# Causal masking of attention scores on VectorE: two per-bank multiplies merged into one two-bank multiply, with its place in the interleaved schedule

A Trainium2 kernel in raw Bass, reviewed for correctness before it was run.

## The reference

~~~python
import numpy as np
import jax
import jax.numpy as jnp
def _softmax(x, axis=-1):
    return jax.nn.softmax(x, axis=axis)
def _gelu(x):
    return jax.nn.gelu(x, approximate=True)
def _silu(x):
    return jax.nn.silu(x)
def _sigmoid(x):
    return jax.nn.sigmoid(x)
def _layernorm(x, axis=-1, eps=1e-05):
    m = jnp.mean(x, axis=axis, keepdims=True)
    v = jnp.var(x, axis=axis, keepdims=True)
    return (x - m) / jnp.sqrt(v + eps)
def _scatter_add(tgt, idx, src, axis=0):
    return tgt.at[idx].add(src)
def _segment_sum(src, seg, n):
    return jax.ops.segment_sum(src, seg, n)
kernel_name = 'mk_lm_tower_d1_tok_ids512_r4_e95f8c'
def setup_inputs(seed: int=0):
    np.random.seed(seed)
    _w = jnp.asarray
    def _rec_inputs():
        import jax
        import jax.numpy as jnp
        _rk = jax.random.key(seed)
        x = jax.random.randint(jax.random.fold_in(_rk, 1), (32, 512), 0, 64, jnp.int32)
        return x
    x = _rec_inputs()
    def _L0_tok_setup():
        import jax, jax.numpy as jnp
        import numpy as np
        B, S, H = (8, 2048, 128)
        VOCAB = 25000
        NGRAM_NS = (3, 4, 5, 6, 7, 8)
        def _ngram_hash(bytes_seq, n, vocab):
            b, s = bytes_seq.shape
            L = s - n + 1
            ngrams = jnp.stack([bytes_seq[:, j:j + L] for j in range(n)], axis=-1)
            weights = jnp.power(jnp.float32(256.0), jnp.arange(n, dtype=jnp.float32))
            hash_values = jnp.sum(ngrams.astype(jnp.float32) * weights, axis=-1)
            return (hash_values % vocab).astype(jnp.int32)
        key = jax.random.key(seed)
        ks = jax.random.split(key, 6)
        bytes_input = jax.random.randint(ks[0], (B, S), 0, 64, dtype=jnp.int32)
        byte_emb = jax.random.normal(ks[1], (64, H), dtype=jnp.float32) * 0.02
        ngram_emb = jax.random.normal(ks[2], (6, VOCAB, H), dtype=jnp.float32) * 0.02
        ngram_gates = jnp.ones((6,), dtype=jnp.float32)
        lim = 1.0 / np.sqrt(2 * H)
        W_enc = jax.random.uniform(ks[3], (H, 2 * H), dtype=jnp.float32, minval=-lim, maxval=lim)
        b_enc = jax.random.uniform(ks[4], (H,), dtype=jnp.float32, minval=-lim, maxval=lim)
        return {'bytes_input': bytes_input, 'byte_emb': byte_emb, 'ngram_emb': ngram_emb, 'ngram_gates': ngram_gates, 'W_enc': W_enc, 'b_enc': b_enc}
    _L0_tok_all = _L0_tok_setup()
    _L0_tok_in = {k: v for k, v in _L0_tok_all.items() if k in ('byte_emb', 'ngram_emb', 'ngram_gates', 'W_enc', 'b_enc')}
    del _L0_tok_all
    def _L0_attn_setup():
        import jax, jax.numpy as jnp
        import numpy as np
        H, HEADS, LAYERS = (128, 4, 3)
        HD = H // HEADS
        FFN = 4 * H
        B, S = (4, 512)
        EPS = 1e-05
        SCALE_BASE = 512.0
        GAMMAS = (1.0 - np.exp(np.linspace(np.log(1.0 / 32.0), np.log(1.0 / 512.0), HEADS))).astype(np.float32)
        def _xpos(x, downscale):
            L, d = (x.shape[-2], x.shape[-1])
            half = d // 2
            s = (jnp.arange(half, dtype=jnp.float32) + 0.4 * d) / (1.4 * d)
            pos = jnp.arange(L, dtype=jnp.float32)
            scale = s[None, :] ** (pos[:, None] / SCALE_BASE)
            inv_freq = 1.0 / 10000.0 ** (jnp.arange(half, dtype=jnp.float32) / half)
            ang = pos[:, None] * inv_freq[None, :]
            if downscale:
                scale = 1.0 / scale
            sin_s = jnp.repeat(jnp.sin(ang) * scale, 2, axis=-1)
            cos_s = jnp.repeat(jnp.cos(ang) * scale, 2, axis=-1)
            x1, x2 = (x[..., 0::2], x[..., 1::2])
            rot = jnp.stack([-x2, x1], axis=-1).reshape(x.shape)
            return x * cos_s + rot * sin_s
        def _layernorm(x, w, b):
            m = x.mean(-1, keepdims=True)
            v = ((x - m) ** 2).mean(-1, keepdims=True)
            return (x - m) / jnp.sqrt(v + EPS) * w + b
        def _decay_mask(L):
            n = jnp.arange(L)
            nm = n[:, None] - n[None, :]
            g = jnp.asarray(GAMMAS)
            return jnp.where((nm >= 0)[None], g[:, None, None] ** jnp.maximum(nm, 0)[None], 0.0)
        def _msr(X, WQ, WK, WV, WG, WO, gnw, gnb, D):
            Q = _xpos(jnp.einsum('bsh,nhd->bnsd', X, WQ), False)
            K = _xpos(jnp.einsum('bsh,nhd->bnsd', X, WK), True)
            V = jnp.einsum('bsh,nhd->bnsd', X, WV)
            A = jnp.einsum('bnsd,bntd->bnst', Q, K) * D[None]
            Y = jnp.einsum('bnst,bntd->bnsd', A, V)
            Y = jnp.transpose(Y, (0, 2, 1, 3))
            m = Y.mean(-1, keepdims=True)
            v = ((Y - m) ** 2).mean(-1, keepdims=True)
            Yn = ((Y - m) / jnp.sqrt(v + EPS)).reshape(X.shape[0], X.shape[1], H) * gnw + gnb
            G = X @ WG
            return G * jax.nn.sigmoid(G) * Yn @ WO
        def _reference_tuple_inner(X, WQ, WK, WV, WG, WO, gn_w, gn_b, ln1_w, ln1_b, ln2_w, ln2_b, ffn_w1, ffn_b1, ffn_w2, ffn_b2):
            D = _decay_mask(X.shape[1])
            for l in range(LAYERS):
                Y = _msr(_layernorm(X, ln1_w[l], ln1_b[l]), WQ[l], WK[l], WV[l], WG[l], WO[l], gn_w[l], gn_b[l], D) + X
                Hn = _layernorm(Y, ln2_w[l], ln2_b[l])
                X = jax.nn.gelu(Hn @ ffn_w1[l] + ffn_b1[l], approximate=False) @ ffn_w2[l] + ffn_b2[l] + Y
            return (X, jnp.einsum('bsh,bth->bst', X, X))
        key = jax.random.key(seed)
        ks = jax.random.split(key, 10)
        rn = lambda k, shape, sc: jax.random.normal(k, shape, jnp.float32) * sc
        return {'X': rn(ks[0], (B, S, H), 1.0), 'WQ': rn(ks[1], (LAYERS, HEADS, H, HD), 1.0 / H), 'WK': rn(ks[2], (LAYERS, HEADS, H, HD), 1.0 / H), 'WV': rn(ks[3], (LAYERS, HEADS, H, HD), 1.0 / H), 'WG': rn(ks[4], (LAYERS, H, H), 1.0 / H), 'WO': rn(ks[5], (LAYERS, H, H), 1.0 / H), 'gn_w': jnp.ones((LAYERS, H), jnp.float32), 'gn_b': jnp.zeros((LAYERS, H), jnp.float32), 'ln1_w': jnp.ones((LAYERS, H), jnp.float32), 'ln1_b': jnp.zeros((LAYERS, H), jnp.float32), 'ln2_w': jnp.ones((LAYERS, H), jnp.float32), 'ln2_b': jnp.zeros((LAYERS, H), jnp.float32), 'ffn_w1': rn(ks[6], (LAYERS, H, FFN), (2.0 / (H + FFN)) ** 0.5), 'ffn_b1': jnp.zeros((LAYERS, FFN), jnp.float32), 'ffn_w2': rn(ks[7], (LAYERS, FFN, H), (2.0 / (H + FFN)) ** 0.5), 'ffn_b2': jnp.zeros((LAYERS, H), jnp.float32)}
    _L0_attn_all = _L0_attn_setup()
    _L0_attn_in = {k: v for k, v in _L0_attn_all.items() if k in ('WQ', 'WK', 'WV', 'WG', 'WO', 'gn_w', 'gn_b', 'ln1_w', 'ln1_b', 'ln2_w', 'ln2_b', 'ffn_w1', 'ffn_b1', 'ffn_w2', 'ffn_b2')}
    del _L0_attn_all
    def _L0_ffn_setup():
        import jax, jax.numpy as jnp
        import numpy as np
        B, N, D, E = (8, 2048, 128, 8)
        H = 2 * D
        key = jax.random.key(seed)
        ks = jax.random.split(key, 7)
        s = 0.02
        return {'x': jax.random.normal(ks[0], (B, N, D), dtype=jnp.float32), 'W1': jax.random.normal(ks[1], (E, D, H), dtype=jnp.float32) * s, 'b1': jnp.zeros((E, H), dtype=jnp.float32), 'W2': jax.random.normal(ks[2], (E, H, D), dtype=jnp.float32) * s, 'b2': jnp.zeros((E, D), dtype=jnp.float32), 'Wg': jax.random.normal(ks[3], (D, E), dtype=jnp.float32) * s, 'bg': jnp.zeros((E,), dtype=jnp.float32)}
    _L0_ffn_all = _L0_ffn_setup()
    _L0_ffn_in = {k: v for k, v in _L0_ffn_all.items() if k in ('W1', 'b1', 'W2', 'b2', 'Wg', 'bg')}
    del _L0_ffn_all
    return {'x': x, 'L0_tok_byte_emb': _L0_tok_in['byte_emb'], 'L0_tok_ngram_emb': _L0_tok_in['ngram_emb'], 'L0_tok_ngram_gates': _L0_tok_in['ngram_gates'], 'L0_tok_W_enc': _L0_tok_in['W_enc'], 'L0_tok_b_enc': _L0_tok_in['b_enc'], 'L0_attn_WQ': _L0_attn_in['WQ'], 'L0_attn_WK': _L0_attn_in['WK'], 'L0_attn_WV': _L0_attn_in['WV'], 'L0_attn_WG': _L0_attn_in['WG'], 'L0_attn_WO': _L0_attn_in['WO'], 'L0_attn_gn_w': _L0_attn_in['gn_w'], 'L0_attn_gn_b': _L0_attn_in['gn_b'], 'L0_attn_ln1_w': _L0_attn_in['ln1_w'], 'L0_attn_ln1_b': _L0_attn_in['ln1_b'], 'L0_attn_ln2_w': _L0_attn_in['ln2_w'], 'L0_attn_ln2_b': _L0_attn_in['ln2_b'], 'L0_attn_ffn_w1': _L0_attn_in['ffn_w1'], 'L0_attn_ffn_b1': _L0_attn_in['ffn_b1'], 'L0_attn_ffn_w2': _L0_attn_in['ffn_w2'], 'L0_attn_ffn_b2': _L0_attn_in['ffn_b2'], 'L0_ffn_W1': _L0_ffn_in['W1'], 'L0_ffn_b1': _L0_ffn_in['b1'], 'L0_ffn_W2': _L0_ffn_in['W2'], 'L0_ffn_b2': _L0_ffn_in['b2'], 'L0_ffn_Wg': _L0_ffn_in['Wg'], 'L0_ffn_bg': _L0_ffn_in['bg']}
def reference(x, L0_tok_byte_emb, L0_tok_ngram_emb, L0_tok_ngram_gates, L0_tok_W_enc, L0_tok_b_enc, L0_attn_WQ, L0_attn_WK, L0_attn_WV, L0_attn_WG, L0_attn_WO, L0_attn_gn_w, L0_attn_gn_b, L0_attn_ln1_w, L0_attn_ln1_b, L0_attn_ln2_w, L0_attn_ln2_b, L0_attn_ffn_w1, L0_attn_ffn_b1, L0_attn_ffn_w2, L0_attn_ffn_b2, L0_ffn_W1, L0_ffn_b1, L0_ffn_W2, L0_ffn_b2, L0_ffn_Wg, L0_ffn_bg):
    import jax
    import jax.numpy as jnp
    def _L0_tok_ref(bytes_input, byte_emb, ngram_emb, ngram_gates, W_enc, b_enc):
        import jax, jax.numpy as jnp
        import numpy as np
        B, S, H = (8, 2048, 128)
        VOCAB = 25000
        NGRAM_NS = (3, 4, 5, 6, 7, 8)
        def _ngram_hash(bytes_seq, n, vocab):
            b, s = bytes_seq.shape
            L = s - n + 1
            ngrams = jnp.stack([bytes_seq[:, j:j + L] for j in range(n)], axis=-1)
            weights = jnp.power(jnp.float32(256.0), jnp.arange(n, dtype=jnp.float32))
            hash_values = jnp.sum(ngrams.astype(jnp.float32) * weights, axis=-1)
            return (hash_values % vocab).astype(jnp.int32)
        b, s = bytes_input.shape
        byte_embeds = byte_emb[bytes_input]
        acc = jnp.zeros((b, s, H), dtype=byte_embeds.dtype)
        for i, n in enumerate(NGRAM_NS):
            idx = _ngram_hash(bytes_input, n, VOCAB)
            e = ngram_emb[i][idx]
            gate = jax.nn.sigmoid(ngram_gates[i])
            scaled = e / jnp.float32(n) * gate
            acc = acc.at[:, :s - n + 1].add(scaled)
        ngram_mean = acc / jnp.float32(len(NGRAM_NS))
        combined = jnp.concatenate([byte_embeds, ngram_mean], axis=-1)
        encoded = jnp.einsum('bsd,hd->bsh', combined, W_enc) + b_enc
        return encoded
    def _L0_attn_ref(X, WQ, WK, WV, WG, WO, gn_w, gn_b, ln1_w, ln1_b, ln2_w, ln2_b, ffn_w1, ffn_b1, ffn_w2, ffn_b2):
        import jax, jax.numpy as jnp
        import numpy as np
        H, HEADS, LAYERS = (128, 4, 3)
        HD = H // HEADS
        FFN = 4 * H
        B, S = (4, 512)
        EPS = 1e-05
        SCALE_BASE = 512.0
        GAMMAS = (1.0 - np.exp(np.linspace(np.log(1.0 / 32.0), np.log(1.0 / 512.0), HEADS))).astype(np.float32)
        def _xpos(x, downscale):
            L, d = (x.shape[-2], x.shape[-1])
            half = d // 2
            s = (jnp.arange(half, dtype=jnp.float32) + 0.4 * d) / (1.4 * d)
            pos = jnp.arange(L, dtype=jnp.float32)
            scale = s[None, :] ** (pos[:, None] / SCALE_BASE)
            inv_freq = 1.0 / 10000.0 ** (jnp.arange(half, dtype=jnp.float32) / half)
            ang = pos[:, None] * inv_freq[None, :]
            if downscale:
                scale = 1.0 / scale
            sin_s = jnp.repeat(jnp.sin(ang) * scale, 2, axis=-1)
            cos_s = jnp.repeat(jnp.cos(ang) * scale, 2, axis=-1)
            x1, x2 = (x[..., 0::2], x[..., 1::2])
            rot = jnp.stack([-x2, x1], axis=-1).reshape(x.shape)
            return x * cos_s + rot * sin_s
        def _layernorm(x, w, b):
            m = x.mean(-1, keepdims=True)
            v = ((x - m) ** 2).mean(-1, keepdims=True)
            return (x - m) / jnp.sqrt(v + EPS) * w + b
        def _decay_mask(L):
            n = jnp.arange(L)
            nm = n[:, None] - n[None, :]
            g = jnp.asarray(GAMMAS)
            return jnp.where((nm >= 0)[None], g[:, None, None] ** jnp.maximum(nm, 0)[None], 0.0)
        def _msr(X, WQ, WK, WV, WG, WO, gnw, gnb, D):
            Q = _xpos(jnp.einsum('bsh,nhd->bnsd', X, WQ), False)
            K = _xpos(jnp.einsum('bsh,nhd->bnsd', X, WK), True)
            V = jnp.einsum('bsh,nhd->bnsd', X, WV)
            A = jnp.einsum('bnsd,bntd->bnst', Q, K) * D[None]
            Y = jnp.einsum('bnst,bntd->bnsd', A, V)
            Y = jnp.transpose(Y, (0, 2, 1, 3))
            m = Y.mean(-1, keepdims=True)
            v = ((Y - m) ** 2).mean(-1, keepdims=True)
            Yn = ((Y - m) / jnp.sqrt(v + EPS)).reshape(X.shape[0], X.shape[1], H) * gnw + gnb
            G = X @ WG
            return G * jax.nn.sigmoid(G) * Yn @ WO
        def _reference_tuple_inner(X, WQ, WK, WV, WG, WO, gn_w, gn_b, ln1_w, ln1_b, ln2_w, ln2_b, ffn_w1, ffn_b1, ffn_w2, ffn_b2):
            D = _decay_mask(X.shape[1])
            for l in range(LAYERS):
                Y = _msr(_layernorm(X, ln1_w[l], ln1_b[l]), WQ[l], WK[l], WV[l], WG[l], WO[l], gn_w[l], gn_b[l], D) + X
                Hn = _layernorm(Y, ln2_w[l], ln2_b[l])
                X = jax.nn.gelu(Hn @ ffn_w1[l] + ffn_b1[l], approximate=False) @ ffn_w2[l] + ffn_b2[l] + Y
            return (X, jnp.einsum('bsh,bth->bst', X, X))
        return _reference_tuple_inner(X, WQ, WK, WV, WG, WO, gn_w, gn_b, ln1_w, ln1_b, ln2_w, ln2_b, ffn_w1, ffn_b1, ffn_w2, ffn_b2)[0]
    def _L0_ffn_ref(x, W1, b1, W2, b2, Wg, bg):
        import jax, jax.numpy as jnp
        import numpy as np
        B, N, D, E = (8, 2048, 128, 8)
        H = 2 * D
        Bs, Ns, Ds = x.shape
        xf = x.reshape(Bs * Ns, Ds)
        logits = xf @ Wg + bg
        idx = jnp.argmax(logits, axis=-1)
        out = jnp.zeros_like(xf)
        num_experts = W1.shape[0]
        for e in range(num_experts):
            h = jax.nn.relu(xf @ W1[e] + b1[e])
            y = h @ W2[e] + b2[e]
            out = jnp.where((idx == e)[:, None], y, out)
        return out.reshape(Bs, Ns, Ds)
    h = _L0_tok_ref(x, L0_tok_byte_emb, L0_tok_ngram_emb, L0_tok_ngram_gates, L0_tok_W_enc, L0_tok_b_enc)
    h = h + _L0_attn_ref(_layernorm(h, axis=-1), L0_attn_WQ, L0_attn_WK, L0_attn_WV, L0_attn_WG, L0_attn_WO, L0_attn_gn_w, L0_attn_gn_b, L0_attn_ln1_w, L0_attn_ln1_b, L0_attn_ln2_w, L0_attn_ln2_b, L0_attn_ffn_w1, L0_attn_ffn_b1, L0_attn_ffn_w2, L0_attn_ffn_b2)
    h = h + _L0_ffn_ref(_layernorm(h, axis=-1), L0_ffn_W1, L0_ffn_b1, L0_ffn_W2, L0_ffn_b2, L0_ffn_Wg, L0_ffn_bg)
    return h
_drawn_inputs = setup_inputs
def setup_inputs(seed=0):
    import zlib
    import numpy as np
    out = dict(_drawn_inputs(seed))
    spreads = {'L0_tok_ngram_gates': (1.0, 0.6),
     'L0_attn_gn_w': (1.0, 0.6),
     'L0_attn_gn_b': (0.0, 0.8),
     'L0_attn_ln1_w': (1.0, 0.6),
     'L0_attn_ln1_b': (0.0, 0.8),
     'L0_attn_ln2_w': (1.0, 0.2),
     'L0_attn_ln2_b': (0.0, 0.1),
     'L0_attn_ffn_b1': (0.0, 0.1),
     'L0_attn_ffn_b2': (0.0, 0.1),
     'L0_ffn_b1': (0.0, 0.493),
     'L0_ffn_b2': (0.0, 0.1),
     'L0_ffn_bg': (0.0, 0.1)}
    factors = {'L0_tok_ngram_emb': 3.587,
     'L0_attn_WQ': 6.827,
     'L0_attn_WK': 6.734,
     'L0_attn_WV': 6.729,
     'L0_attn_WG': 8.0,
     'L0_attn_WO': 7.866}
    for name, (base, spread) in spreads.items():
        noise = np.random.default_rng([zlib.crc32(name.encode()), seed]).standard_normal(out[name].shape)
        drawn = base * np.exp(spread * noise) if base else spread * noise
        out[name] = jnp.asarray(drawn.astype(out[name].dtype))
    for name, factor in factors.items():
        out[name] = (out[name] * factor).astype(out[name].dtype)
    return out
~~~

## The kernel before

This version passed the check below.

Parts that the change does not touch are left out, as marked.

~~~python
from contextlib import ExitStack
import numpy as np
import concourse.bass as bass
from concourse import mybir
F32 = mybir.dt.float32
BF16 = mybir.dt.bfloat16
I32 = mybir.dt.int32
U32 = mybir.dt.uint32
ALU = mybir.AluOpType
ACT = mybir.ActivationFunctionType
AX_X = mybir.AxisListType.X
P = 128
S = 512
CH = S // P
H = 128
HEADS = 4
HD = H // HEADS
LAYERS = 3
FFN = 512
FB = FFN // P
VOCAB = 64
GRAMS = (3, 4, 5, 6, 7, 8)
NG = len(GRAMS)
HASHES = 25000
E = 8
EH = 256
EB = EH // P
DONE = 1 << 20
LATER_GATHERS = (7.05, 12.5, 21.34, 22.17, 59.24, 65.47, 86.1, 94.55, 101.98, 104.91, 113.22, 119.36)
LAGS = ((0.13, 11.99), (28.45, 40.29))
EARLY = ((-15.83, 3.58), (12.53, 32.61))
CLOSING = ((2.51, 3.01), (1.38, 3.83))
AT = {
    "pool rstd1": ((-139.22, 1.25, -0.98), (30.42, 0.23, 2.59)),
    "pool rstd2": ((0.88, 3.18, -0.17), (2.66, -0.51, 1.12)),
    "act norm1_T": ((1.29, 1.52, 2.77), (0.56, 1.08, 1.61)),
    "act v": ((7.66, 6.26, 6.92), (5.21, 4.94, 5.61)),
    "act qkT": ((-16.09, 11.55, 9.1), (9.62, 11.74, 10.73)),
    "act sq": ((18.03, 15.9, 15.93), (17.63, 14.56, 13.21)),
    "act ss1": ((28.36, 25.69, 24.99), (27.65, 28.8, 26.91)),
    "act xn2": ((0.82, 1.45, 1.33), (-109.33, -33.81, -41.77)),
    "act norm2_T": ((-35.85, -42.41, -72.9), (0.78, 0.73, 1.76)),
    "act gelu0": ((5.4, 9.81, 6.31), (6.16, 6.44, 6.42)),
    "act gelu1": ((-134.82, -7.92, -73.48), (-159.26, -94.17, 4.46)),
    "act ss2": ((11.18, 10.89, 95.87), (9.34, 11.76, 29.12)),
    "dve xn1": ((-2.27, 1.45, 0.96), (-2.42, 0.6, 3.33)),
    "dve rope": ((5.9, 7.87, 6.39), (6.56, 6.62, 8.53)),
    "dve sw": ((10.38, -58.69, -49.78), (4.29, 8, -64.65)),
    "dve kv": ((14.11, 12.21, 9.36), (10.93, 11.19, 9.28)),
    "dve mask0": ((16.65, 14.05, 14.9), (16.67, 15.68, 10.8)),
    "dve mask1": ((-1.7, -33.72, -32.34), (-36.06, -32.27, 11.41)),
    "dve ms": ((19.48, 19.3, 20.55), (21.98, 21.81, 20.47)),
    "dve z": ((27.16, 24.15, 22.82), (27.06, 24.88, 22.94)),
    "act spread": ((22.14, 20.49, 22.99), (20.35, 21.05, 19.83)),
    "pe rT_y": ((24.3, 23.2, 23.08), (24.48, 23.38, 22.64)),
    "pool gr": ((24.96, 21.64, 24.88), (24.83, 21.82, 18.14)),
    "pool rstd0": ((51.77,), (57.67,)),
    "pool rstd": ((62.57,), (70.51,)),
    "pool rstd_r": ((16.97,), (7.01,)),
    "dve y1": ((29.04, 29.69, 26.66), (29, 26.27, 26.21)),
    "dve x": ((13.9, 11.06, 16.58), (10.52, 12.38, 13.63)),
    "pe norm1_T": ((2.64, 2.69, 3.1), (1.32, 1.29, 2.19)),
    "pe proj": ((6.17, 5.01, 5.6), (5.91, 4.82, 6.75)),
    "pe qkT": ((9.33, 8.8, 7.51), (8.91, 9.87, 9.3)),
    "pe kv": ((11.45, -17.31, -1.51), (-4.56, -26.85, -12.82)),
    "pe scores": ((16.13, 11.83, 10), (13.06, 13.16, 11.05)),
    "pe values": ((17.88, 15.83, 15.35), (18.96, 15.38, 14.6)),
    "pe ms": ((19.61, 18.87, 19.12), (19.95, 19.28, 19.63)),
    "pe o": ((25.43, 25.45, 26.23), (27.37, 26.7, 25.2)),
    "pe norm2_T": ((2.03, 2.97, 3.14), (2.82, 0.95, 1.33)),
    "pe w1": ((6.27, 5.49, 5.35), (5.91, 6.71, 5.32)),
    "pe w2_0": ((9.22, 9.18, 10.23), (8.89, 9.61, 11.67)),
    "pe w2_1": ((11.46, -132.44, 12.33), (-49.97, 11.66, -38.19)),
    "pool scatter": ((98.5,), (101.64,)),
    "act accT": ((26.72,), (27.22,)),
    "act h0": ((46.45,), (41.18,)),
    "act ss0": ((59.79,), (61.15,)),
    "act rT": ((24.83,), (31.58,)),
    "dve onehot": ((0.56,), (5.89,)),
    "dve acc2": ((2.63,), (-79.01,)),
    "dve acc4": ((7.19,), (7.13,)),
    "dve mom0": ((47.79,), (51.47,)),
    "dve x0": ((54.93,), (62.34,)),
    "dve row": ((3.11,), (3.47,)),
    "dve rn": ((18.94,), (10.8,)),
    "dve pick": ((45.96,), (49.17,)),
    "dve slot": ((61.41,), (63.79,)),
    "pe accT": ((23.38,), (25.44,)),
    "pe h0": ((40.44,), (42.45,)),
    "pe rT": ((23.48,), (33.89,)),
    "pe logits": ((44.06,), (45.06,)),
    "pe places": ((59.99,), (61.99,)),
}
TILE = 512
TC = TILE // P
SETS = 4
SUB = 256
SC = SUB // P
EPS = 1e-5
ROW = H + 4
NORMS = 2 * LAYERS
OWN = NORMS - 1
APART = 0.35
WIDE = H + 1
LT_COLS = 4 * H + WIDE + FFN + FB * WIDE
EXPERT_COLS = EH + EB * H + EB + H
def columns(widths):
    at, out = 0, {}
    for name, width in widths:
        out[name] = slice(at, at + width)
        at += width
    return out, at
CONST, CONST_COLS = columns([
    ("cos", CH * 2 * H), ("sin", CH * 2 * H), ("causal", P), ("heads", P), ("eye", P),
    ("before", P), ("gram_scale", NG), ("beyond", 1), ("vocab", 1), ("byte", 1), ("token", CH), ("rank", E),
    ("region", E), ("half", 16), ("tile", 80), ("gram_row", NG),
    ("parity", 2)])
PARAM, PARAM_COLS = columns([
    ("ln1_w", LAYERS), ("ln1_b", LAYERS), ("ln2_w", LAYERS), ("ln2_b", LAYERS), ("gn_w", LAYERS),
    ("gn_b", LAYERS), ("ffn_b1", LAYERS * FB), ("gates", NG), ("bg", E), ("wg", E), ("enc_byte", H),
    ("enc_gram", H), ("byte_emb", VOCAB), ("b_enc", H), ("ffn_b2", LAYERS * WIDE)])
LW, _ = columns([("qk", 2 * H), ("v", H), ("g", H), ("o", WIDE), ("w1", FFN), ("w2", FB * WIDE)])
EW, _ = columns([("w1", EH), ("w2", EB * H), ("b1", EB), ("b2", H)])
def constants(n_tokens):
    c = np.zeros((P, CONST_COLS), np.float32)
    f32 = np.float32
    half = HD // 2
    s = (np.arange(half, dtype=f32) + f32(0.4 * HD)) / f32(1.4 * HD)
    pos = np.arange(S, dtype=f32)
    inv_freq = (f32(1.0) / f32(10000.0) ** (np.arange(half, dtype=f32) / f32(half))).astype(f32)
    ang = (pos[:, None] * inv_freq[None, :]).astype(f32).astype(np.float64)
    scale = s[None, :].astype(np.float64) ** (pos[:, None].astype(np.float64) / 512.0)
    gammas = (1.0 - np.exp(np.linspace(np.log(1.0 / 32.0), np.log(1.0 / 512.0), HEADS))).astype(f32)
    decay = gammas.astype(np.float64)[None, :] ** pos[:, None].astype(np.float64)
    sign = np.tile([-1.0, 1.0], half)
    cos, sin = np.repeat(np.cos(ang), 2, 1), np.repeat(np.sin(ang), 2, 1) * sign
    up = np.repeat(scale, 2, 1)[:, None, :] * decay[:, :, None]
    both = [(cos[:, None, :] * m, sin[:, None, :] * m) for m in (up, 1.0 / up)]
    for k, name in enumerate(("cos", "sin")):
        t = np.stack([both[0][k], both[1][k]], 1).reshape(CH, P, 2 * H)
        c[:, CONST[name]] = t.transpose(1, 0, 2).reshape(P, -1)
    i = np.arange(P)
    c[:, CONST["causal"]] = i[None, :] >= i[:, None]
    c[:, CONST["heads"]] = i[None, :] // HD == i[:, None] // HD
    c[:, CONST["eye"]] = np.eye(P)
    c[:, CONST["before"]] = i[:, None] < i[None, :]
    c[:, CONST["gram_scale"]] = [0.5 / (n * NG) for n in GRAMS]
    c[:, CONST["beyond"]] = np.where(i[:, None] % CH == CH - 1, NG * HASHES, 0)
    c[:, CONST["gram_row"]] = [k * HASHES for k in range(NG)]
    c[:, CONST["vocab"]] = i[:, None]
    c[:, CONST["byte"]] = i[:, None] % VOCAB
    c[:, CONST["token"]] = i[:, None] + np.arange(CH)[None, :] * P
    c[:, CONST["rank"]] = E - np.arange(E)
    c[:, CONST["region"]] = np.arange(E) * (n_tokens + TILE)
    c[:, CONST["half"]] = -0.5
    c[:, CONST["tile"]] = np.arange(80)
    c[:, CONST["parity"]] = (i[:, None] // HD) % 2 == np.arange(2)[None, :]
    return c
def tower_program(nc, x, gram_table, layer_w, params, consts, expert_w, out):
    n_tokens = out.shape[0]
# ... lines 161 to 168 left out
    slots = nc.dram_tensor("routed_rows", (E * region + TILE, ROW), F32, kind="Internal").ap()
    with ExitStack() as ctx:
        def sb(name, shape, dt=F32):
            return ctx.enter_context(nc.sbuf_tensor(name, shape, dt))
        def sem(name):
            return ctx.enter_context(nc.semaphore(name))
# ... lines 175 to 187 left out
        ones_bf = sb("ones_bf", [P, P], BF16)
        vmean = sb("vmean", [P, HEADS])
        cos_v = con[:, CONST["cos"]].rearrange("p (c n) -> p c n", c=CH)
        sin_v = con[:, CONST["sin"]].rearrange("p (c n) -> p c n", c=CH)
        causal = con[:, CONST["causal"]]
        eye = con[:, CONST["eye"]]
        def const(name):
# ... lines 195 to 206 left out
        X = two(sb, "X", [P, CH, WIDE + 1])
# ... lines 208 to 220 left out
        V = two(sb, "V", [P, CH, H])
# ... lines 222 to 224 left out
        kv = two(sb, "kv", [P, CH - 1, H])
        qm = two(sb, "qm", [P, 2, HEADS, 2 * P])
        sq = two(sb, "sq", [P, CH, H])
        ms = two(sb, "ms", [P, CH * HEADS])
        gr = two(sb, "gr", [P, CH * HEADS])
        zp = two(sb, "zp", [P, S])
        hid = two(sb, "hid", [P, 2, FB, 2 * P])
        A = [hid[s][:, :, :, :].rearrange("p h (c x) (y q) -> p h c (x y) q", c=2, q=P) for s in range(2)]
# ... lines 233 to 255 left out
        GP = NG * P
# ... lines 257 to 280 left out
        psum = ctx.enter_context(nc.psum_tensor("psum", [P, 8, 512], F32))
        def bank(s, k):
            return psum[:, 4 * s + k, :]
        def chunks(ap):
            return ap.rearrange("p (c n) -> p c n", c=CH)
        s_con, s_par, s_lw, s_x = sem("con_loaded"), sem("par_loaded"), sem("lw_loaded"), sem("x_loaded")
# ... lines 287 to 321 left out
        kv_s = two(sem, "states_ready")
        sc_p = two(sem, "scores_in_psum")
        sc_s = two(sem, "scores_masked")
        y_p = two(sem, "y_in_psum")
        y_sq = two(sem, "y_squared")
# ... lines 327 to 368 left out
        ATTEND, FEED = 29.8, 14.4
        FIRST, EMBED, ROUTE = 20, 70.6, 62
# ... lines 371 to 410 left out
        CS = [slice(2 * h, 2 * h + 2) for h in range(2)]
        TS = [slice(2 * h * P, (2 * h + 2) * P) for h in range(2)]
# ... lines 413 to 488 left out
        def _(pool):
# ... lines 490 to 495 left out
            def times(k):
                return mult_i[:, k:k + 1].to_broadcast([P, NG * P])
            def flat(a):
                return a.rearrange("p g n -> p (g n)")
# ... lines 500 to 533 left out
            def rstd_in_place(ap):
                return pool.tensor_tensor(ap, ap, const("half")[:, 0:2].unsqueeze(2), ALU.pow)
            def embed(it, s, h):
                yield at("pool rstd0", h)
# ... lines 538 to 543 left out
            def attend(it, s, l, h):
# ... lines 545 to 547 left out
                yield at("pool gr", h, l)
                n = CH * HEADS // 2
                c = slice(h * n, (h + 1) * n)
                pool.wait_ge(y_ms[s], nth(it * LAYERS + l, 2, h))
# ... lines 552 to 579 left out
        def _(act):
            act.wait_ge(s_par, 16)
            act.activation(gate[:, :], param("gates"), ACT.Tanh, scale=0.5).then_inc(s_gate_t, 1)
            def embed(it, s, h):
# ... lines 584 to 587 left out
                act.wait_ge(h0_p[s], nth(it, 2, h))
                act.activation(h0[s][it % 2][:, CS[h], :], chunks(bank_b(s, h))[:, 0:2, :], ACT.Copy).then_inc(h0_s[s], 1)
                yield at("act ss0", h)
                act.wait_ge(x0_s[s], nth(it, 2, h))
# ... lines 592 to 604 left out
            def attend(it, s, l, h):
# ... lines 606 to 609 left out
                act.wait_ge(proj_p[s], nth(k, 4, 2 * h + 1))
                act.activation(V[s][:, CS[h], :], chunks(bank_a(s, h))[:, 0:2, :], ACT.Copy)
                act.activation(tg[s][:, TS[h]], bank_a(s, h)[:, 2 * P:], ACT.Tanh, scale=0.5).then_inc(tg_s[s], 1)
                yield at("act qkT", h, l)
# ... lines 614 to 620 left out
                act.wait_ge(y_p[s], nth(k, 2, h))
                act.activation(sq[s][:, CS[h], :], chunks(bank_a(s, h))[:, 0:2, :], ACT.Square)
                act.activation(zp[s][:, TS[h]], bank_a(s, h)[:, 0:2 * P], ACT.Copy, scale=param("gn_w", l))\
                   .then_inc(y_sq[s], 1)
                yield at("act spread", h, l)
                n = CH * HEADS // 2
                act.wait_ge(y_r[s], nth(k, 2, h))
                act.activation(xn[s][:, CS[h], :].rearrange("p c (n d) -> p (c n) d", d=HD),
                               gr[s][:, h * n:(h + 1) * n].unsqueeze(2).to_broadcast([P, n, HD]), ACT.Copy)\
                   .then_inc(y_rb[s], 1)
                yield at("act ss1", h, l)
# ... lines 632 to 693 left out
        def _(dve):
# ... lines 695 to 743 left out
            dve.wait_ge(s_con, 16)
            dve.tensor_tensor(hv, hv, const("gram_row").unsqueeze(2).to_broadcast([P, NG, P]), ALU.add)\
               .then_inc(s_v, 1)
            step[0] += 1
# ... lines 748 to 752 left out
            dve.wait_ge(s_hash_T, 1)
            dve.tensor_copy(idx_all[:, 0:4, 0:rows], psum[:, 0, :].rearrange("p (g n) -> p g n", g=4)[:, :, 0:rows])
            dve.tensor_copy(idx_all[:, 4:6, 0:rows],
                            psum[:, 1, 0:2 * P].rearrange("p (g n) -> p g n", g=2)[:, :, 0:rows]).then_inc(s_hash_f, 1)
            dve.wait_ge(s_gate_t, 1)
            link(dve.scalar_tensor_tensor(gate[:, :], gate[:, :], 1.0, const("gram_scale"), ALU.add, ALU.mult))
            dve.wait_ge(s_hash_T, 2)
            link(dve.tensor_tensor(pemb[:, :], psum[:, 2, 0:H], param("b_enc"), ALU.add))
            def split_pemb():
                rest = pemb[:, :]
# ... lines 763 to 776 left out
            for s in range(2):
                dve.tensor_scalar(row[s][:, :, H:H + 1].bitcast(I32), const("token").unsqueeze(2), float((s - 2) * S), None,
                                  ALU.add)
                dve.memset(row[s][:, :, H + 3:H + 4], 0.0)
            dve.wait_ge(s_lw, 16)
            def centred(w):
                link(dve.tensor_reduce(w[:, :, 0:1], w[:, :, 1:], axis=AX_X, op=ALU.add))
                link(dve.tensor_scalar(w[:, :, 0:1], w[:, :, 0:1], 1.0 / H, None, ALU.mult))
                link(dve.tensor_tensor(w[:, :, 1:], w[:, :, 1:], w[:, :, 0:1].to_broadcast([P, w.shape[1], H]), ALU.subtract))
            centred(param("ffn_b2").rearrange("p (l n) -> p l n", l=LAYERS))
            def split_bias2():
                rest = param("ffn_b2")
                for n in range(3):
                    link(dve.tensor_copy(bias2_part[n][:, :], rest))
                    if n < 2:
                        link(dve.tensor_tensor(bias2_rest[:, :], rest, bias2_part[n][:, :], ALU.subtract))
                        rest = bias2_rest[:, :]
                link(dve.tensor_scalar(bias2[:, :], bias2_part[0][:, :], eye[:, 0:1], None, ALU.mult))
                for n in (1, 2):
                    link(dve.scalar_tensor_tensor(bias2[:, :], bias2_part[n][:, :], eye[:, n:n + 1], bias2[:, :],
                                                  ALU.mult, ALU.add))
                link(dve.tensor_scalar(below_three[:, :], const("vocab"), 3.0, None, ALU.is_lt))
                dve.tensor_scalar(three_bf[:, :], ones_bf[:, :], below_three[:, :], None, ALU.mult)
            split_bias2()
            for s in range(2):
                dve.memset(X0[s][:, :, 0:1], 0.0)
                for buf in (X0, X, Y1):
                    dve.memset(buf[s][:, :, WIDE:WIDE + 1], (EPS * H) ** 0.5)
            for l in range(LAYERS):
                wv = lw[:, l, LW["v"]].rearrange("p (n d) -> p n d", d=HD)
                link(dve.tensor_reduce(vmean[:, :], wv, axis=AX_X, op=ALU.add))
                link(dve.tensor_scalar(lw[:, l, LW["o"]], lw[:, l, LW["o"]], 0.5, None, ALU.mult))
                centred(lw[:, l, LW["o"]].unsqueeze(1))
                centred(lw[:, l, LW["w2"]].rearrange("p (f n) -> p f n", f=FB))
                link(dve.scalar_tensor_tensor(wv, vmean[:, :].unsqueeze(2).to_broadcast([P, HEADS, HD]),
                                              -1.0 / HD, wv, ALU.mult, ALU.add))
            link(dve.memset(pad[:, :, H:H + 1].bitcast(I32), n_tokens))
            link(dve.memset(pad[:, :, H + 2:H + 3], 1.0))
            dve.sem_inc(s_hash_f, 1)
            def norm_apply(s, h, src, scale):
                dve.tensor_tensor(xn[s][:, CS[h], :], src[s][:, CS[h], 1:WIDE],
                                  scale[s][:, CS[h]].unsqueeze(2).to_broadcast([P, 2, H]), ALU.mult).then_inc(n_out[s][h], 1)
            def side_norm(s, h, src, moments, ready):
                for c in half_chunks(h):
                    last = dve.bn_stats(side_stats[s][:, c, :], src[:, c, :])
                link(last)
                for c in half_chunks(h):
                    last = dve.bn_aggr(moments[:, c, :], side_stats[s][:, c, :])
                link(last)
                dve.tensor_scalar(moments[:, CS[h], 1:2], moments[:, CS[h], 1:2], EPS, None, ALU.add).then_inc(ready, 1)
            def side_norm_apply(s, h, src, moments, dst):
                for c in half_chunks(h):
                    last = dve.tensor_scalar(dst[:, c, :], src[:, c, :], moments[:, c, 0:1], moments[:, c, 1:2],
                                             ALU.subtract, ALU.mult)
                return last
            def embed(it, s, h):
                yield at("dve onehot", h)
                dve.wait_ge(x_in[s], (it + 1) * 16)
                if it:
                    dve.wait_ge(h0_p[s], nth(it - 1, 2, h))
                dve.tensor_scalar(onehot[s][:, TS[h]], xb[s][:, TS[h]], const("byte"), None,
                                  ALU.is_equal).then_inc(hot[s], 1)
                dve.wait_ge(g_done[s][h], (it + 1) * (16 * NG * 2))
                acc = side_n[s][:, CS[h], :]
                for g in range(NG):
                    if g in (2, 4):
                        yield at(f"dve acc{g}", h)
                    if g == 0:
                        last = dve.tensor_scalar(acc, grams[s][:, g, CS[h], :], gate[:, g:g + 1], None, ALU.mult)
                    else:
                        dve.wait_ge(acc_step[s][h], nth(it, NG, g - 1))
                        last = dve.scalar_tensor_tensor(acc, grams[s][:, g, CS[h], :], gate[:, g:g + 1], acc,
                                                        ALU.mult, ALU.add)
                    last.then_inc(acc_step[s][h], 1)
                yield at("dve mom0", h)
                dve.wait_ge(h0_s[s], nth(it, 2, h))
                side_norm(s, h, h0[s][it % 2], side_mom[s], x0_mom[s])
                yield at("dve x0", h)
                dve.wait_ge(x0_scale[s], nth(it, 2, h))
                side_norm_apply(s, h, h0[s][it % 2], side_mom[s], X0[s][:, :, 1:WIDE]).then_inc(x0_s[s], 1)
            def attend(it, s, l, h):
                k = it * LAYERS + l
                cs, ts = CS[h], TS[h]
                a, b = bank_a(s, h), bank_b(s, h)
                yield at("dve xn1", h, l)
                if l == 0:
                    dve.wait_ge(x0_r[s], nth(it, 2, h))
                    norm_apply(s, h, X0, rstd0)
                else:
                    dve.wait_ge(n_rstd[s][h], nth(it, OWN, 2 * l - 1))
                    norm_apply(s, h, X, rstd)
                yield at("dve rope", h, l)
                dve.wait_ge(proj_p[s], nth(k, 4, 2 * h))
                dve.tensor_tensor(qk[s][:, cs, :], b.rearrange("p (c n) -> p c n", c=2), cos_v[:, cs, :], ALU.mult)
                link(dve.tensor_tensor(qk2[s][:, h].rearrange("p c (m t) -> p (c m) t", t=2),
                                  b.rearrange("p (m t) -> p m t", t=2)[:, :, ::-1],
                                  sin_v[:, cs, :].rearrange("p c (m t) -> p (c m) t", t=2), ALU.mult))
                dve.tensor_tensor(qk[s][:, cs, :], qk[s][:, cs, :], qk2[s][:, h], ALU.add).then_inc(rope[s], 1)
                yield at("dve sw", h, l)
                dve.wait_ge(tg_s[s], nth(k, 2, h))
                dve.scalar_tensor_tensor(sw[s][:, ts], tg[s][:, ts], 1.0, a[:, 2 * P:], ALU.add, ALU.mult)\
                   .then_inc(sw_s[s], 1)
                yield at("dve kv", h, l)
                own = (2, 1)[h]
                dve.wait_ge(kv_p[s], nth(k, 2, h))
                dve.tensor_tensor(kv[s][:, 2 * h:2 * h + own, :], a[:, 0:own * H].rearrange("p (c n) -> p c n", n=H),
                                  const("heads").unsqueeze(1).to_broadcast([P, own, H]), ALU.mult).then_inc(kv_m[s], 1)
                dve.wait_ge(kv_m[s], nth(k, 2, h))
                if h == 1:
                    dve.wait_ge(kv_s[s], nth(k, 2, 0))
                c = h + 1
                dve.tensor_tensor(kv[s][:, c, :], kv[s][:, c - 1, :], kv[s][:, c, :], ALU.add).then_inc(kv_s[s], 1)
                for m in range(2):
                    yield at(f"dve mask{m}", h, l)
                    dve.wait_ge(sc_p[s], nth(k, 4, 2 * h + m))
                    dve.tensor_tensor(A[s][:, h, m], chunks((a, b)[m]), causal.unsqueeze(1).to_broadcast([P, HEADS, P]),
                                      ALU.mult).then_inc(sc_s[s], 1)
                n = CH * HEADS // 2
                yield at("dve ms", h, l)
                dve.wait_ge(ms_p[s], nth(k, 2, h))
                dve.tensor_scalar(ms[s][:, h * n:(h + 1) * n], a[:, 2 * P:2 * P + n], 1.0 / HD, EPS, ALU.mult, ALU.add)\
                   .then_inc(y_ms[s], 1)
                yield at("dve z", h, l)
                dve.wait_ge(rT_y[s], nth(k, 2, h))
                link(dve.tensor_tensor(zp[s][:, ts], a[:, 2 * P:], zp[s][:, ts], ALU.mult))
                dve.scalar_tensor_tensor(zp[s][:, ts], zp[s][:, ts], param("gn_b", l), sw[s][:, ts], ALU.add, ALU.mult)\
                   .then_inc(z_s[s], 1)
                yield at("dve y1", h, l)
                dve.wait_ge(o_p[s], nth(k, 2, h))
                dve.tensor_tensor(Y1[s][:, cs, 0:WIDE], wide(a), (X if l else X0)[s][:, cs, 0:WIDE], ALU.add)\
                   .then_inc(y1_s[s], 1)
            def feed(it, s, l, h):
                k = it * LAYERS + l
                cs = CS[h]
                yield at("dve x", h, l)
                dve.wait_ge(ff_p[s], nth(k, 2, h))
                dve.wait_ge(y1_s[s], nth(k, 2, h))
                dve.tensor_tensor(X[s][:, cs, 0:WIDE], wide(bank_a(s, h)), Y1[s][:, cs, 0:WIDE], ALU.add).then_inc(x_s[s], 1)
            def route(it, s, h):
                cs = CS[h]
                moments = row[s][:, :, H + 1:H + 3]
                yield at("dve row", h)
                if it:
                    dve.wait_ge(r_done[s], it * (16 * CH))
                dve.wait_ge(x_s[s], nth(it * LAYERS + LAYERS - 1, 2, h))
                token = row[s][:, cs, H:H + 1].bitcast(I32)
                dve.tensor_scalar(token, token, float(2 * S), None, ALU.add)
                for c in half_chunks(h):
                    last = dve.scalar_tensor_tensor(row[s][:, c, 0:H], X[s][:, c, 1:WIDE], X[s][:, c, 0:1],
                                                    h0[s][it % 2][:, c, :], ALU.add, ALU.add)
                link(last)
                side_norm(s, h, row[s][:, :, 0:H], moments, r_mom[s])
                yield at("dve rn", h)
                dve.wait_ge(r_scale[s], nth(it, 2, h))
                side_norm_apply(s, h, row[s][:, :, 0:H], moments, side_n[s]).then_inc(r_n[s], 1)
                def each(a):
                    return a.unsqueeze(2).to_broadcast([P, 2, E])
                yield at("dve pick", h)
                dve.wait_ge(r_lg[s], nth(it, 2, h))
                link(dve.tensor_tensor(logit[s][:, cs, :],
                                          bank_b(s, h)[:, 0:2 * E].rearrange("p (c e) -> p c e", e=E),
                                          param("bg").unsqueeze(1).to_broadcast([P, 2, E]), ALU.add))
                link(dve.tensor_reduce(top[s][:, cs], logit[s][:, cs, :], axis=AX_X, op=ALU.max))
                for c in half_chunks(h):
                    last = dve.scalar_tensor_tensor(picked[s][:, c, :], logit[s][:, c, :], top[s][:, c:c + 1],
                                                    const("rank"), ALU.is_ge, ALU.mult)
                link(last)
                link(dve.tensor_reduce(top[s][:, cs], picked[s][:, cs, :], axis=AX_X, op=ALU.max))
                dve.tensor_tensor(pick_bf[s][:, cs, :], picked[s][:, cs, :], each(top[s][:, cs]), ALU.is_equal)\
                   .then_inc(r_pk[s], 1)
                yield at("dve slot", h)
                dve.wait_ge(r_pos[s], nth(it, 2, h))
                places = bank_b(s, h)
                for c in half_chunks(h):
                    i = c % 2
                    link(dve.tensor_tensor(base[:, c + 1, :], places[:, (2 + i) * E:(3 + i) * E], base[:, c, :], ALU.add))
                link(dve.tensor_tensor(place[s][:, cs, :], places[:, 0:2 * E].rearrange("p (c e) -> p c e", e=E),
                                          base[:, cs, :], ALU.add))
                if h == 1:
                    dve.tensor_copy(base[:, 0, :], base[:, CH, :])
                link(dve.tensor_tensor(place[s][:, cs, :], place[s][:, cs, :], pick_bf[s][:, cs, :], ALU.mult))
                link(dve.tensor_reduce(slot_f[s][:, cs], place[s][:, cs, :], axis=AX_X, op=ALU.add))
                link(dve.tensor_scalar(slot[s][:, cs], slot_f[s][:, cs], 0.0, None, ALU.add))
                dve.tensor_copy(slot_f[s][:, cs], slot[s][:, cs]).then_inc(r_slot[s], 1)
            main_program(embed, attend, feed, route)
            tile_no = con[0:1, CONST["tile"]][:, 0:later]
            link(dve.tensor_tensor(cnt[0:1, 0, :], base[0:1, 0, :], con[0:1, CONST["region"]], ALU.subtract))
            link(dve.tensor_scalar(cnt_i[0:1, 0, :], cnt[0:1, 0, :], -1.0, 0.0, ALU.add, ALU.max))
            link(dve.tensor_scalar(cnt_i[0:1, 0, :], cnt_i[0:1, 0, :], SUB.bit_length() - 1, None,
                                   ALU.logical_shift_right))
            link(dve.tensor_copy(cnt[0:1, 1, :], cnt_i[0:1, 0, :]))
            link(dve.tensor_copy(cum[0:1, 0:1], cnt[0:1, 1, 0:1]))
            for e in range(1, E):
                link(dve.tensor_tensor(cum[0:1, e:e + 1], cum[0:1, e - 1:e], cnt[0:1, 1, e:e + 1], ALU.add))
            link(dve.tensor_tensor(past, cum[0:1, :].unsqueeze(1).to_broadcast([1, later, E]),
                                   tile_no.unsqueeze(2).to_broadcast([1, later, E]), ALU.is_le))
            link(dve.tensor_reduce(tiled[0:1, 0, :], past, axis=AX_X, op=ALU.add))
            link(dve.tensor_tensor(pastn, past,
                                   cnt[0:1, 1, :].unsqueeze(1).to_broadcast([1, later, E]), ALU.mult))
            link(dve.tensor_reduce(tiled[0:1, 1, :], pastn, axis=AX_X, op=ALU.add))
            link(dve.tensor_tensor(tiled[0:1, 2, :], tile_no, tiled[0:1, 1, :], ALU.subtract))
            link(dve.tensor_scalar(tiled[0:1, 2, :], tiled[0:1, 2, :], float(SUB), float(SUB), ALU.mult, ALU.add))
            link(dve.scalar_tensor_tensor(tiled[0:1, 2, :], tiled[0:1, 0, :], float(region), tiled[0:1, 2, :],
                                          ALU.mult, ALU.add))
            link(dve.tensor_scalar(sched[0:1, 0, :], tiled[0:1, 2, :], float(E * region), None, ALU.min))
            dve.tensor_scalar(sched[0:1, 1, :], tiled[0:1, 0, :], float(E - 1), None, ALU.min).then_inc(e_sched, 1)
            def normed(it, j):
                dve.wait_ge(e_in[j], (it + 1) * 32)
                for c in range(TC):
                    last = dve.tensor_scalar(exn[j][:, c, :], er[j][:, c, 0:H], er[j][:, c, H + 1:H + 2],
                                             er[j][:, c, H + 2:H + 3], ALU.subtract, ALU.mult)
                last.then_inc(e_xn, 1)
            def biased(it, j, first=False):
                dve.wait_ge(e_w[j], (it + 1) * 32)
                if not first:
                    dve.wait_ge(e_ys, nth(it - 1, SETS, j + 2))
                for t in range(2):
                    c = slice(SC * t, SC * (t + 1))
                    dve.tensor_tensor(ehb[j][:, c, :], er[j][:, c, 0:H],
                                      ew[2 * j + t][:, EW["b2"]].unsqueeze(1).to_broadcast([P, SC, H]), ALU.add)
                dve.tensor_copy(e_id_in[:, j, :].unsqueeze(2), er[j][:, :, H:H + 1].bitcast(U32)).then_inc(e_hb, 1)
            def result(it, j, first=False):
                dve.wait_ge(e_yp, nth(it, SETS, j))
                dve.wait_ge(e_hb, nth(it, SETS, j))
                if not first:
                    wait_apart(dve, e_out[j], it * (16 * TC), waits_passed)
                dve.tensor_copy(e_id[:, j, :], e_id_in[:, j, :])
                dve.tensor_tensor(ey[j][:, :, :], chunks(bank(j % 2, 3)), ehb[j][:, :, :], ALU.add).then_inc(e_ys, 1)
            def tiles_of(it, first=False):
                for j in range(SETS):
# ... lines 1007 to 1024 left out
        def _(pe):
# ... lines 1026 to 1029 left out
            for g in range(NG):
                last = pe.transpose(psum[:, g // 4, (g % 4) * P:(g % 4) * P + P], hv[:, g, :], eye)
            last.then_inc(s_hash_T, 1)
            pe.wait_ge(s_par, 16)
            mm(psum[0:VOCAB, 2, 0:H], param("byte_emb"), param("enc_byte"))
            mm(psum[VOCAB:P, 2, 0:H], param("byte_emb"), param("enc_byte")).then_inc(s_hash_T, 1)
            pe.wait_ge(s_hash_f, 5)
            def transposes(dst, src, cs):
# ... lines 1038 to 1049 left out
            def embed(it, s, h):
# ... lines 1051 to 1058 left out
                if it:
                    pe.wait_ge(sc_s[s], nth((it - 1) * LAYERS + 2, 4, 2 * h + 1))
                for c in half_chunks(h):
                    mm(bank_b(s, h)[:, chunk(c % 2)], side_T[s][:, chunk(c)], param("enc_gram"), c % 2 == 0, False)
# ... lines 1063 to 1066 left out
            def attend(it, s, l, h):
# ... lines 1068 to 1097 left out
                for i in range(2):
                    for r in range(2):
# ... lines 1100 to 1102 left out
                        if i == 1:
                            last.then_inc(sc_p[s], 1)
                yield at("pe values", h, l)
                pe.wait_ge(kv_s[s], nth(k, 2, h))
                pe.wait_ge(sc_s[s], nth(k, 4, 2 * h + 1))
                for c in half_chunks(h):
                    if c:
                        mm(a[:, chunk(c % 2)], kv[s][:, c - 1, :], qkT[s][:, h, 0, c % 2, :], c < 3, False)
                for c in half_chunks(h):
                    i = c % 2
                    for n in range(HEADS):
                        d = slice(n * HD, (n + 1) * HD)
                        last = mm(a[d, chunk(i)], V[s][:, c, d], A[s][:, h, n // 2, 2 * i + n % 2, :], False, i == 1)
# ... lines 1116 to 1118 left out
                for c in half_chunks(h):
                    last = mm(a[:, 2 * P + c % 2 * HEADS:2 * P + (c % 2 + 1) * HEADS], sq[s][:, c, :],
                              const("heads").rearrange("p (n d) -> p n d", d=HD)[:, :, 0])
                last.then_inc(ms_p[s], 1)
# ... lines 1123 to 1158 left out
            def route(it, s, h):
# ... lines 1160 to 1162 left out
                if it + 1 < pairs:
                    pe.wait_ge(sc_s[s], nth(k, 4, 2 * h + 1))
                half_transposes(b, side_n[s], h).then_inc(rT_p[s], 1)
                yield at("pe logits", h)
# ... lines 1167 to 1174 left out
                if it + 1 < pairs:
                    pe.wait_ge(sc_s[s], nth(k + 1, 4, 2 * h + 1))
                p = pick_bf[s][:, CS[h], :].rearrange("p c e -> p (c e)")
                mm(b[:, 0:2 * E], before_bf[:, :], p)
# ... lines 1179 to 1243 left out
def kernel(**inputs):
# ... lines 1245 to 1249 left out
    args = [nc.dram_tensor(k, v.shape, mybir.dt.from_np(v.dtype), kind="ExternalInput").ap()
            for k, v in arrays.items()]
    out = nc.dram_tensor("out", (batches * S, H), F32, kind="ExternalOutput").ap()
# ... lines 1253 to 1256 left out
~~~

## The change

Each half-chunk of attention left its scores in two neighbouring PSUM banks, and VectorE masked them with two separate multiplies. The change masks both banks in one `tensor_tensor` over a `[P, 2, HEADS, P]` view, so the fixed cost of one VectorE instruction is saved per stream, layer and half. It waits for the second of the two score increments and raises `sc_s` by 2, so every consumer count stays as it was. The "dve mask0" entry of the schedule table goes away and the merged step keeps "dve mask1".

~~~diff
--- before.py
+++ after.py
@@ -46,9 +46,8 @@
     "dve xn1": ((-2.27, 1.45, 0.96), (-2.42, 0.6, 3.33)),
     "dve rope": ((5.9, 7.87, 6.39), (6.56, 6.62, 8.53)),
     "dve sw": ((10.38, -58.69, -49.78), (4.29, 8, -64.65)),
     "dve kv": ((14.11, 12.21, 9.36), (10.93, 11.19, 9.28)),
-    "dve mask0": ((16.65, 14.05, 14.9), (16.67, 15.68, 10.8)),
     "dve mask1": ((-1.7, -33.72, -32.34), (-36.06, -32.27, 11.41)),
     "dve ms": ((19.48, 19.3, 20.55), (21.98, 21.81, 20.47)),
     "dve z": ((27.16, 24.15, 22.82), (27.06, 24.88, 22.94)),
     "act spread": ((22.14, 20.49, 22.99), (20.35, 21.05, 19.83)),
@@ -885,13 +884,14 @@
                 if h == 1:
                     dve.wait_ge(kv_s[s], nth(k, 2, 0))
                 c = h + 1
                 dve.tensor_tensor(kv[s][:, c, :], kv[s][:, c - 1, :], kv[s][:, c, :], ALU.add).then_inc(kv_s[s], 1)
-                for m in range(2):
-                    yield at(f"dve mask{m}", h, l)
-                    dve.wait_ge(sc_p[s], nth(k, 4, 2 * h + m))
-                    dve.tensor_tensor(A[s][:, h, m], chunks((a, b)[m]), causal.unsqueeze(1).to_broadcast([P, HEADS, P]),
-                                      ALU.mult).then_inc(sc_s[s], 1)
+                yield at("dve mask1", h, l)
+                dve.wait_ge(sc_p[s], nth(k, 4, 2 * h + 1))
+                dve.tensor_tensor(A[s][:, h, :],
+                                  psum[:, 4 * s + 2 * h:4 * s + 2 * h + 2, :].rearrange("p m (n q) -> p m n q", q=P),
+                                  causal.unsqueeze(1).unsqueeze(1).to_broadcast([P, 2, HEADS, P]),
+                                  ALU.mult).then_inc(sc_s[s], 2)
                 n = CH * HEADS // 2
                 yield at("dve ms", h, l)
                 dve.wait_ge(ms_p[s], nth(k, 2, h))
                 dve.tensor_scalar(ms[s][:, h * n:(h + 1) * n], a[:, 2 * P:2 * P + n], 1.0 / HD, EPS, ALU.mult, ALU.add)\
~~~

## The check

The check is the build for the chip, then a run in the instruction-level simulator with its race detector on. The run must end, and the outputs must be finite and agree with the reference within bounds. The ways it can end:

A. it passes
B. a data race: two accesses to the same memory (SBUF, PSUM or DRAM) that nothing orders, a PSUM bank conflict among them
C. a semaphore race: a wait that different increments can meet, or an increment or clear that is not ordered with a wait and can change what the wait sees
D. deadlock or hang: instructions wait on each other for ever, whether the build finds the cycle, the simulator stops, or the run times out
E. NaN or inf turns up in an output or on the way
F. wrong values: finite, but they differ from the reference by more than the check allows
G. a read of memory that was never written or still holds another tile's data, or an access out of bounds
H. the build refuses the kernel: no space, an operand or instruction that the hardware rules do not allow, or a check of the builder such as low-precision accumulation
I. the chip stops the program with an error

## The review, before the run

**Order of the interleaved program (least trusted).** Each engine's program is merged from generators that yield `at(name, h, l)`. The merging code is not shown. The natural reading is an absolute time of `LAGS[s][h]` plus `l * (ATTEND + FEED)`, which is 44.2 per layer, plus the `AT` entry. An entry smaller than the preceding step's then means "run at once after it".

Five of the six "dve mask1" entries are of that kind: -1.7, -33.72, -32.34, -36.06 and -32.27. Before the change they meant "directly after mask0". With mask0 gone they mean "directly after `dve kv`". VectorE therefore blocks on `sc_p` earlier in its in-order queue, ahead of steps that used to precede the mask. Only h=1, l=2 (11.41 after kv 9.28) keeps a late slot.

This is harmless only if no PE step ahead of those scores needs a VectorE step that has moved behind the mask. The test case is stream s=1, h=1, l=0 (start 40.29) against s=0, h=0, l=1 (start 44.33).

- VectorE: kv(1,1,0) is at 40.29+10.93 = 51.22, and the merged mask follows at once. rope(0,0,1) is at 44.33+7.87 = 52.20. The old mask0(1,1,0) was at 56.96, after that rope.
- PE: qkT(0,0,1) is at 44.33+8.80 = 53.13. scores(1,1,0) is at 40.29+13.06 = 53.35.

The mask waits for scores(1,1,0). PE reaches those scores only after qkT(0,0,1). That step transposes the rotated `qk`, so it must wait for `rope[0]`, although its wait line is not shown. The rope is queued on VectorE behind the waiting mask, which closes a cycle. The old order had no such cycle. Reading `LAGS` as `[h][s]` leaves both starts unchanged. The PE margin is 0.22.

Three other windows, worked the same way, come out clear:
- s0h0 l1: xn1(0,1,1) at 56.79 moves behind the mask, but PE's norm1_T for it is at 57.48, after the scores at 56.16.
- s0h1 l1: z(0,0,1) moves behind, but `pe o` at 69.78 follows the scores at 69.35. ACT's qkT at 67.93 just precedes ss1(1,1,0) at 67.94.
- s1h1 l1: z(1,0,1) moves behind, and `pe o` at 98.10 follows the scores at 97.65.

**`sc_s` counts.** The old code gave two increments of 1 per half and the new code gives one of 2. The visible waits are all `nth(..., 4, 2 * h + 1)`, which are even totals 4k+2 and 4k+4. None needs the odd value. kv of h=1 waits for `kv_s` of h=0, and all three h=0 masks come directly after their `dve kv`, so the halves cannot swap.

**`sc_p` counts.** PE increments once per bank at `i == 1`. `nth(k, 4, 2 * h + 1)` is the second increment, so both banks are complete before the read.

**PSUM.** The operand spans two banks in one VectorE read, which the Trainium skill's "Advanced Engine Details and Errata" permits. `psum[:, 4 * s + 2 * h:4 * s + 2 * h + 2, :]` equals (a, b) if `bank_a` and `bank_b` are neighbouring slots 2h and 2h+1. Those definitions are not shown. Only one input is in PSUM. PE's next write to bank a is in `pe values`, which waits for `sc_s`.

**`A` buffer.** `A[s][:, h, :]` is `[P, 2, 4, 128]`, contiguous within the half. The next reader is `pe values`, behind the same wait. Earlier readers of `hid` are ordered through PE's queue and `sc_p`, as before.

**Shapes and legality.** All three operands are `[P, 2, 4, 128]`: a partition dim and three free dims. `causal` has steps 0, 0, 1. The increment of 2 on a compute instruction is the only other builder question.

**Numerics.** The products and dtype are the same. No new uninitialised read appears.

Chances: A 14%, B 3%, C 2%, D 69%, E 1%, F 2%, G 1%, H 7%, I 1%.

Forecast: D

## The result

The version deadlocked.

~~~text
DeadlockException: Deadlock detected!
simulate(): machine quiescent with 34 timeline(s) still parked — deadlock:
  core 0 I-12000: parked on SemWait { wait: SyncWait { sync_type: semaphore, id: 183, ant_name: Some("scores_in_psum1"), wait_mode: sem_ge_imm, wait_value: Some(4), wait_reg: None }, receive_overhead_ns: 11 }
  core 0 I-124: parked on SemWait { wait: SyncWait { sync_type: semaphore, id: 118, ant_name: Some("onehot_ready0"), wait_mode: sem_ge_imm, wait_value: Some(4), wait_reg: None }, receive_overhead_ns: 0 }
  core 0 I-21685: parked on DeviceAcquire { device: Engine { engine: PE, component: WAIT_STAGE }, role: OTHER, parts: DeviceParts { mask: 65535, mode: 0 } }
  core 0 I-21685: parked on SemWait { wait: SyncWait { sync_type: semaphore, id: 170, ant_name: Some("rope_ready0"), wait_mode: sem_ge_imm, wait_value: Some(3), wait_reg: None }, receive_overhead_ns: 29 }
  core 0 I-21686: parked on DeviceAcquire { device: Engine { engine: PE, component: WAIT_STAGE }, role: OTHER, parts: DeviceParts { mask: 65535, mode: 0 } }
  core 0 I-21687: parked on DeviceAcquire { device: Engine { engine: PE, component: WAIT_STAGE }, role: OTHER, parts: DeviceParts { mask: 65535, mode: 0 } }
  core 0 I-21688: parked on DeviceAcquire { device: Engine { engine: PE, component: WAIT_STAGE }, role: OTHER, parts: DeviceParts { mask: 65535, mode: 0 } }
  core 0 I-21690: parked on DeviceAcquire { device: Engine { engine: PE, component: WAIT_STAGE }, role: OTHER, parts: DeviceParts { mask: 65535, mode: 0 } }
  core 0 I-21691: parked on DeviceAcquire { device: Engine { engine: PE, component: WAIT_STAGE }, role: OTHER, parts: DeviceParts { mask: 65535, mode: 0 } }
  core 0 I-21693: parked on DeviceAcquire { device: Engine { engine: PE, component: WAIT_STAGE }, role: OTHER, parts: DeviceParts { mask: 65535, mode: 0 } }
  core 0 I-5123: parked on DeviceAcquire { device: Engine { engine: Activation, component: WAIT_STAGE }, role: OTHER, parts: DeviceParts { mask: 65535, mode: 0 } }
  core 0 I-5123: parked on SemWait { wait: SyncWait { sync_type: semaphore, id: 136, ant_name: Some("layer_output_ready0"), wait_mode: sem_ge_imm, wait_value: Some(2), wait_reg: None }, receive_overhead_ns: 8 }
  core 0 I-5124: parked on DeviceAcquire { device: Engine { engine: Activation, component: WAIT_STAGE }, role: OTHER, parts: DeviceParts { mask: 65535, mode: 0 } }
  core 0 I-5126: parked on DeviceAcquire { device: Engine { engine: Activation, component: WAIT_STAGE }, role: OTHER, parts: DeviceParts { mask: 65535, mode: 0 } }
[cut]
~~~

## The repair

A later version passed the same check. Against the failing version:

~~~diff
--- before.py
+++ after.py
@@ -41,19 +41,19 @@
     "act xn2": ((0.82, 1.45, 1.33), (-109.33, -33.81, -41.77)),
     "act norm2_T": ((-35.85, -42.41, -72.9), (0.78, 0.73, 1.76)),
     "act gelu0": ((5.4, 9.81, 6.31), (6.16, 6.44, 6.42)),
     "act gelu1": ((-134.82, -7.92, -73.48), (-159.26, -94.17, 4.46)),
     "act ss2": ((11.18, 10.89, 95.87), (9.34, 11.76, 29.12)),
     "dve xn1": ((-2.27, 1.45, 0.96), (-2.42, 0.6, 3.33)),
     "dve rope": ((5.9, 7.87, 6.39), (6.56, 6.62, 8.53)),
     "dve sw": ((10.38, -58.69, -49.78), (4.29, 8, -64.65)),
     "dve kv": ((14.11, 12.21, 9.36), (10.93, 11.19, 9.28)),
-    "dve mask1": ((-1.7, -33.72, -32.34), (-36.06, -32.27, 11.41)),
+    "dve mask0": ((16.65, 14.05, 14.9), (16.67, 15.68, 10.8)),
     "dve ms": ((19.48, 19.3, 20.55), (21.98, 21.81, 20.47)),
     "dve z": ((27.16, 24.15, 22.82), (27.06, 24.88, 22.94)),
     "act spread": ((22.14, 20.49, 22.99), (20.35, 21.05, 19.83)),
     "pe rT_y": ((24.3, 23.2, 23.08), (24.48, 23.38, 22.64)),
     "pool gr": ((24.96, 21.64, 24.88), (24.83, 21.82, 18.14)),
     "pool rstd0": ((51.77,), (57.67,)),
     "pool rstd": ((62.57,), (70.51,)),
     "pool rstd_r": ((16.97,), (7.01,)),
     "dve y1": ((29.04, 29.69, 26.66), (29, 26.27, 26.21)),
@@ -879,19 +879,19 @@
                 own = (2, 1)[h]
                 dve.wait_ge(kv_p[s], nth(k, 2, h))
                 dve.tensor_tensor(kv[s][:, 2 * h:2 * h + own, :], a[:, 0:own * H].rearrange("p (c n) -> p c n", n=H),
                                   const("heads").unsqueeze(1).to_broadcast([P, own, H]), ALU.mult).then_inc(kv_m[s], 1)
                 dve.wait_ge(kv_m[s], nth(k, 2, h))
                 if h == 1:
                     dve.wait_ge(kv_s[s], nth(k, 2, 0))
                 c = h + 1
                 dve.tensor_tensor(kv[s][:, c, :], kv[s][:, c - 1, :], kv[s][:, c, :], ALU.add).then_inc(kv_s[s], 1)
-                yield at("dve mask1", h, l)
+                yield at("dve mask0", h, l)
                 dve.wait_ge(sc_p[s], nth(k, 4, 2 * h + 1))
                 dve.tensor_tensor(A[s][:, h, :],
                                   psum[:, 4 * s + 2 * h:4 * s + 2 * h + 2, :].rearrange("p m (n q) -> p m n q", q=P),
                                   causal.unsqueeze(1).unsqueeze(1).to_broadcast([P, 2, HEADS, P]),
                                   ALU.mult).then_inc(sc_s[s], 2)
                 n = CH * HEADS // 2
                 yield at("dve ms", h, l)
                 dve.wait_ge(ms_p[s], nth(k, 2, h))
                 dve.tensor_scalar(ms[s][:, h * n:(h + 1) * n], a[:, 2 * P:2 * P + n], 1.0 / HD, EPS, ALU.mult, ALU.add)\
~~~

## Why

**The fault.** The merge dropped the first of two yields and kept the second one's name: `yield at("dve mask1", h, l)`. The table still gives that name `((-1.7, -33.72, -32.34), (-36.06, -32.27, 11.41))`. In the old loop, mask1 came after `dve mask0` in the same generator, so a negative entry meant "as soon as mask0 is done". After the change the preceding step is `dve kv`, so five of the six masks run as soon as kv is done. For h=1, l=0 the mask moves from 16.67 to just behind kv at 10.93.

**Order of events.** Take stream 1, h=1, layer 0 (start 40.29) and stream 0, h=0, layer 1 (start 0.13 + 29.8 + 14.4 = 44.33).

- VectorE, in code order: kv(1,1,0) at 51.22, then the merged mask(1,1,0), then rope(0,0,1) at 44.33 + 7.87 = 52.20.
- TensorE, in code order: qkT(0,0,1) at 44.33 + 8.80 = 53.13, then scores(1,1,0) at 40.29 + 13.06 = 53.35.

VectorE is parked at the mask, on `dve.wait_ge(sc_p[s], nth(k, 4, 2 * h + 1))`. With k=0 and h=1 the value is 4, which the tool prints as "scores_in_psum1" with wait_value Some(4). Only TensorE's scores(1,1,0) can give the fourth increment.

TensorE stands ahead of those scores, parked in its wait stage on "rope_ready0" with wait_value Some(3). Increments 1 and 2 belong to the two halves of layer 0. The third is the `.then_inc(rope[s], 1)` of rope(0,0,1), which sits on VectorE behind the parked mask. The two engines hold each other.

The other printed waits fit as followers. ScalarE waits for "layer_output_ready0" to reach 2, which by its name and count is `dve x` of stream 0, h=1, layer 0. At 11.99 + 29.8 + 10.52 = 52.31 that step is also behind the mask. The rest of the list is cut.

**The repair.** Two lines matter: the yield becomes `yield at("dve mask0", h, l)`, and the table gets mask0's six old values back in place of mask1's. Each is later than its kv entry (from 16.65 against 14.11 for the first to 10.8 against 9.28 for the last). Mask(1,1,0) now stands at 40.29 + 16.67 = 56.96, behind rope(0,0,1) at 52.20. TensorE gets its third rope increment, runs the scores, and the mask finds its value.

This cures the fault, because it changes the order of VectorE's queue and no wait is removed. The merged `tensor_tensor`, the two-bank PSUM view, the wait for the second score increment and `.then_inc(sc_s[s], 2)` are the same in the passing version, so none of them is at fault by itself.

**Not settled.** The code that merges the generators, `nth`, and TensorE's own rope wait are left out. The reading of times as start plus table entry is inferred, though both printed wait values fit it. By this reading the early layer-0 masks ahead of it in VectorE's queue (h=0 of both streams, h=1 of stream 0) went through. The run stops at the first cycle, so it does not show whether the early masks that come after it would hang as well. A repair of only the (h=1, l=0) entry was not run.

## On a chip

It should hang on a chip too, until the execution timeout, although no chip run is shown. The cycle lies in the code's own instruction order and semaphores, and the Trainium skill's "Debugging Trainium Hangs" lists an unsatisfiable set of semaphore waits as a usual cause of kernel hangs.

## The review in hindsight

The forecast was right, and so was the mechanism. The deciding step was: "With mask0 gone they mean "directly after `dve kv`"." From there the review sorted steps of two different streams on two engines and found the pair that crosses, mask(1,1,0) against rope(0,0,1). The tool's two main waits, "scores_in_psum1" at 4 and "rope_ready0" at 3, are that pair.

One check was thinner than it looked. The review noted that "Reading `LAGS` as `[h][s]` leaves both starts unchanged", which holds for the deciding pair only. The three windows called clear were worked under `[s][h]` alone, one of them with a margin of 0.01. The run stops before it could test them.

## What to carry to other kernels

When a hand-scheduled program loses or merges a step, check what its place in the schedule was relative to. In a schedule like this one, an entry that is already past means "directly after the preceding step", so deleting that step moves everything anchored to it. For each step that moves earlier in an in-order queue, list what it overtook. Then ask whether the engine that must satisfy its wait first needs one of the overtaken steps, other streams and layers included. Semaphore totals that still match do not rule out such a cycle.
